# Taylor-feature attention with encoder keys and an expert-routed feed-forward network

A Trainium2 kernel in raw Bass, and a series of changes to it. Each change is traced through the code, then its result is given.

`attention` handles 16 sequences in eight rounds of two, and each round runs 16 steps, one per pair of heads. In a step the tensor engine writes scores into the two banks `S`, the scalar engine squares them, the vector engine adds a constant and masks them, and the tensor engine accumulates weighted values in `Y` and denominators in `DEN`. During round `i` the same queues also prepare round `i + 1`: layer norm, a transpose through `TR`, query and key projections through `PR`, and at the end the value projections that the scalar engine copies into `v`. The output projection and residual of round `i - 1` also pass through `TR`. Each engine runs its own queue, and counting semaphores whose targets are functions of `i` order the hand-overs of banks and buffers between them.

## The inputs

The reference program's inputs, by name, type and shape:

~~~text
L0_attn_x: float32 [16, 256, 128]
L0_attn_Wq: float32 [256, 128]
L0_attn_Wk: float32 [256, 128]
L0_attn_Wv: float32 [1024, 128]
L0_attn_Wk_enc: float32 [256, 128]
L0_attn_Wv_enc: float32 [1024, 128]
L0_attn_Wout: float32 [128, 1024]
L0_ffn_Wr: float32 [128, 8]
L0_ffn_W1: float32 [8, 128, 512]
L0_ffn_b1: float32 [8, 512]
L0_ffn_W2: float32 [8, 512, 128]
L0_ffn_b2: float32 [8, 128]
~~~

## The kernel

This version passes the check below. Parts that the changes do not touch are left out, as marked.

~~~python
from contextlib import ExitStack
import concourse.bass as bass
from concourse import mybir
F32 = mybir.dt.float32
BF16 = mybir.dt.bfloat16
F32R = mybir.dt.float32r
I32 = mybir.dt.int32
ALU = mybir.AluOpType
ACT = mybir.ActivationFunctionType
AX_X = mybir.AxisListType.X
P = 128
B, N, D = 16, 256, 128
T = B * N
C = T // P
E = 8
K = T * 2 // E
HID = 512
HC = HID // P
SL = K // P
ROW = D + E
H, FD, HD = 16, 16, 64
ENC = 64
PAIRS = H // 2
LN_EPS = 1e-5
Z_EPS = 1e-12
HEAD_SCALE = 1.0 / (2 * 4.0 ** 2) ** 0.5
HEAD_SHIFT = 0.25 / (2 * HEAD_SCALE)
HALF = 1.0 - HEAD_SHIFT ** 2
BITS = 30
UNROLL = 5
class Steps:
    def __init__(self, engine, sem, start=0):
        self.engine, self.sem, self.n = engine, sem, start
    def done(self, instruction):
        instruction.then_inc(self.sem, 1)
        self.n = self.n + 1
        return self.n
    def after(self, value=None):
        self.engine.wait_ge(self.sem, self.n if value is None else value)
def wait_unless_first(engine, sem, value):
    if not (isinstance(value, int) and value == 0):
        engine.wait_ge(sem, value)
def load_tokens(sp, xt, src, x_in):
    for i in range(4):
        part = slice(8 * i, 8 * i + 8)
        sp.dma_start(xt[:, part, :], src[:, part, :]).then_inc(x_in[i], 16)
def ffn_stage(nc, name, consts, weights, psum, x_acc, table, xt, x_in, mv=None, turn=None):
    acc = x_acc.rearrange("(c p) d -> p c d", p=P)
    QT = 4
    ident = consts["ident"]
    with ExitStack() as ctx:
        def sem(n):
            return ctx.enter_context(nc.semaphore(f"{name}_{n}"))
        def sb(n, shape, dt=F32):
            return ctx.enter_context(nc.sbuf_tensor(f"{name}_{n}", shape, dt))
        flat = C * E
        buf = {
            "rows": sb("rows", [P, C, ROW]), "rstd": sb("rstd", [P, C]), "std": sb("std", [P, C]),
            "tmp32": sb("tmp32", [P, 4, C]), "logitsT": sb("logitsT", [P, 2, 512]), "scores": sb("scores", [P, flat]),
            "work": sb("work", [P, 4, flat]), "sT": sb("sT", [P, flat]), "thr": sb("thr", [P, 1], I32),
            "cand": sb("cand", [P, 1], I32), "take": sb("take", [P, 1], I32), "cmp": sb("cmp", [P, flat]),
# ... lines 62 to 72 left out
            "y": [sb(f"y{u}", [P, SL, D]) for u in range(2)]}
        scores, xnT = buf["scores"], buf["hidden"][:, :, :].rearrange("p k t -> p (k t)")
        rstd, tmp32 = buf["rstd"], buf["tmp32"]
        if x_in:
# ... lines 77 to 135 left out
        def _(sp):
            def load_w1(e, u):
                sp.dma_start(weights["w1"][u][:, :], weights["w1_dram"][bass.ds(e, 1), :, :]
                             .rearrange("e d h -> d (e h)")).then_inc(w1_in[u], 16)
            for u in range(2):
# ... lines 141 to 154 left out
        def _(dve):
            own = Steps(dve, dve_step)
            rows = buf["rows"]
            if x_in:
# ... lines 159 to 163 left out
                for c in range(C):
                    last = own.done(nc.vector.bn_aggr(mv[:, c, :], stats[:, c, :]))
                own.after(last)
            var = mv[:, :, 1]
# ... lines 168 to 214 left out
            PER_BIT = 3
# ... lines 216 to 239 left out
            def ec(t):
                return t[:, :].rearrange("p (e c) -> p e c", e=E)
# ... lines 242 to 244 left out
            def ec_psum(t):
                return t.rearrange("p (e c) -> p e c", e=E)
            def earlier_tiles(mask):
                own.done(nc.vector.tensor_tensor_scan(work[:, 0, :], consts["restart"][:, :], mask[:, :], 0.0,
                                                      ALU.mult, ALU.add))
                own.after()
                return nc.vector.tensor_tensor(buf["before"][:, :], work[:, 0, :], mask[:, :], ALU.subtract)
# ... lines 252 to 279 left out
            PER_LIST = 2
# ... lines 281 to 299 left out
            def take_tokens(e, u):
                for half in range(2):
                    dve.wait_ge(tokT_psum, e * 2 + half + 1)
                    nc.vector.tensor_copy(buf["tokT"][:, 512 * half:512 * half + 512],
                                          psum[half][:, :]).then_inc(tokT_ready, 1)
                if not isinstance(e, int) or e >= 2:
                    dve.wait_ge(y_ready, e * 2 - 2)
                nc.vector.tensor_scalar(buf["gate"][u][:, :], buf["tok"][u][:, :, bass.ds(e + D, 1)]
                                        .rearrange("p j o -> p (j o)"), 0.5, None, ALU.mult).then_inc(gate_ready, 1)
# ... lines 309 to 332 left out
            def split_weights(names):
                for n in names:
                    whole, (high, low) = turn["whole"][n], turn["parts"][n]
                    own_split.done(nc.vector.tensor_copy(high[:, :], whole[:, :]))
                    own_split.after()
                    own_split.done(nc.vector.tensor_tensor(low[:, :], whole[:, :], high[:, :].bitcast(F32), ALU.subtract))
# ... lines 339 to 351 left out
        def _(act):
            act.wait_ge(var_ready, 1)
            nc.scalar.activation(buf["std"][:, :], tmp32[:, 1, :], ACT.Sqrt).then_inc(std_ready, 1)
            for i in range(C // QT):
                act.wait_ge(xnT_psum, i + 1)
                nc.scalar.copy(xnT[:, 512 * i:512 * i + 512], psum[i % 2][:, :]).then_inc(xnT_ready, 1)
                if i % 4 == 3:
                    act.wait_ge(logitsT_psum, i // 4 + 1)
                    nc.scalar.copy(buf["logitsT"][:, i // 4, :], logitsT[i // 4][:, :]).then_inc(logitsT_ready, 1)
            for half in range(2):
                act.wait_ge(shifted_ready, half + 1)
# ... lines 363 to 371 left out
            def expert(e):
                for n in range(2 * HC):
                    half, k = n // HC, n % HC
                    act.wait_ge(hidden_psum, e * (2 * HC) + (n + 1))
                    act.sem_inc(act_turn, 1)
                    nc.scalar.activation(buf["hidden"][:, k, 512 * half:512 * half + 512], hidden_bank[n % 3][:, :],
                                         ACT.Gelu, bias=weights["b1"][:, bass.ds(e * HC + k, 1)]
                                         ).then_inc(hidden_ready, 1)
# ... lines 380 to 383 left out
        def _(pe):
            def route(half):
                pe.wait_ge(xnT_ready, 4 * half + 4)
                for g in range(4):
                    i = 4 * half + g
                    mm = nc.tensor.matmul(logitsT[half][32 * g:32 * g + 32, :], weights["wr"][:, :],
                                          xnT[:, 512 * i:512 * i + 512], start=True, stop=True)
                mm.then_inc(logitsT_psum, 1)
            def turn_logits(half):
                pe.wait_ge(logitsT_ready, half + 1)
                bank = (psum[7], psum[4])[half]
                for q in range(4):
                    mm = nc.tensor.transpose(bank[:, P * q:P * q + P], buf["logitsT"][:, half, P * q:P * q + P],
                                             ident[:, :])
                mm.then_inc(logits_ready, 1)
# ... lines 399 to 439 left out
            def token_list(e):
                pe.wait_ge(onehot_ready, e * 3 + 3)
                for c in range(C):
                    mm = nc.tensor.matmul(list_psum, buf["hi_hot"][:, c, :], buf["lo_val"][:, c, :],
                                          start=(c == 0), stop=(c == C - 1))
                mm.then_inc(list_ready, 1)
            def turn_tokens(e, u):
                for half in range(2):
                    pe.wait_ge(gathered[u][half], (e - u) * (4 * SL) + 8 * SL)
                    for q in range(4):
                        mm = nc.tensor.transpose(psum[half][:, P * q:P * q + P], buf["tok"][u][:, 4 * half + q, 0:D],
                                                 ident[:, :])
                    mm.then_inc(tokT_psum, 1)
            def expert(e, u, lists, turns):
# ... lines 454 to 468 left out
                for half in range(2):
                    pe.wait_ge(hidden_ready, e * (2 * HC) + HC * (half + 1))
                    for q in range(4):
                        for k in range(HC):
                            mm = nc.tensor.matmul(psum[4 + half][:, P * q:P * q + P],
                                                  buf["hidden"][:, k, 512 * half + P * q:512 * half + P * q + P],
                                                  weights["w2"][:, bass.ds(e * HID + k * P, P)],
                                                  start=(k == 0), stop=(k == HC - 1))
                    mm.then_inc(y_psum, 1)
            def turn_weights(first, last):
                for i, (source, _, _) in enumerate(turn["blocks"]):
                    if first <= i < last:
                        if i >= 8 and i % 2 == 0:
                            pe.wait_ge(weights_ready, i // 2 - 3)
                        mm = nc.tensor.transpose(psum[i // 2 % 4][:, P * (i % 2):P * (i % 2) + P], source, ident[:, :])
                        if i % 2:
                            mm.then_inc(weights_turned, 1)
# ... lines 486 to 506 left out
        def _(pool):
# ... lines 508 to 514 left out
            def gather(e, u):
                pool.wait_ge(idx_ready, e + 1)
                if not isinstance(e, int) or e >= 2:
                    pool.wait_ge(gate_ready, e - 1)
                nc.gpsimd.tensor_copy(buf["gather_idx"][u][:, :], buf["idx"][:, bass.ds(e * SL, SL)]
                                      ).then_inc(gather_idx_ready, 1)
                pool.wait_ge(gather_idx_ready, e + 1)
                pool.sem_inc(pool_turn, 1)
                for j in range(SL):
                    nc.gpsimd.indirect_dma_start(
                        out=buf["tok"][u][:, j, :], out_offset=None, in_=table,
                        in_offset=bass.IndirectOffsetOnAxis(ap=buf["gather_idx"][u][:, j:j + 1], axis=0)
                    ).then_inc(gathered[u][2 * j // SL], 16)
            def expert(e, u, gathers):
                if gathers:
                    gather(e + 2, u)
                nc.gpsimd.tensor_copy(buf["scatter_idx"][u][:, :], buf["idx"][:, bass.ds(e * SL, SL)]
                                      ).then_inc(scatter_idx_ready, 1)
                pool.wait_ge(scatter_idx_ready, e + 1)
                wait_unless_first(pool, scattered, e * (16 * SL))
                for half in range(2):
                    pool.wait_ge(y_ready, e * 2 + half + 1)
                    pool.sem_inc(pool_turn, 1)
                    for j in range(4 * half, 4 * half + 4):
                        nc.gpsimd.indirect_dma_start(
                            out=x_acc, out_offset=bass.IndirectOffsetOnAxis(ap=buf["scatter_idx"][u][:, j:j + 1], axis=0),
                            in_=buf["y"][u][:, j, :], in_offset=None, compute_op=ALU.add).then_inc(scattered, 16)
            gather(0, 0)
# ... lines 543 to 551 left out
Q_PART = [0, 0, 1, 1, 0, 2, 1, 2]
K_PART = [0, 1, 0, 1, 2, 0, 2, 1]
SLOTS = len(Q_PART)
HALVES = 2
ROUNDS = B // HALVES
RT = HALVES * N
TILES = RT // P
KW = N + ENC
ROW_GROUP = 32
NCH = H * FD // P
STEPS = HALVES * PAIRS
LN_STEP, SQRT_STEP, TURN_STEP, QK_STEP = 0, 1, 3, 4
LAG = 2
INVERT_STEP = PAIRS + 4
OUT_STEP, RESIDUAL_STEP = (0, 7), (1, 8)
PART_PAIRS = [(0, 0), (0, 1), (1, 0)]
def attention(nc, psum, consts, wT, parts, x, x_new, x_new_mv, scratch):
    with ExitStack() as ctx:
        def sem(n):
            return ctx.enter_context(nc.semaphore(f"attn_{n}"))
        def sb(n, shape, dt=F32):
            return ctx.enter_context(nc.sbuf_tensor(f"attn_{n}", shape, dt))
        x_ln, xn, x_res = sb("x_ln", [P, TILES, D]), sb("xn", [P, TILES, D]), sb("x_res", [P, TILES, D])
        xnT = [sb(f"xnT_{part}", [D, RT], F32R) for part in ("high", "low")]
        xnT_enc = sb("xnT_enc", [D, HALVES, ENC])
        new_stats, new_mv = sb("new_stats", [P, 2, 6]), sb("new_mv", [P, 2, 2])
        stats, mv = sb("stats", [P, TILES, 6]), sb("mv", [P, TILES, 2])
        var, std = sb("var", [P, TILES]), sb("std", [P, TILES])
        ln_tmp, rstd = sb("ln_tmp", [P, 3, TILES]), sb("rstd", [P, TILES])
        q_parts = sb("q_parts", [P, 3, NCH, RT], BF16)
        k_parts = sb("k_parts", [P, 3, NCH, HALVES, KW], BF16)
        rest = [sb(f"rest{u}", [P, RT]) for u in range(2)]
        q_stack = [sb(f"q_stack{a}", [P, H, N], BF16) for a in range(HALVES)]
        k_stack = [sb(f"k_stack{a}", [P, H, KW], BF16) for a in range(HALVES)]
        v = sb("v", [P, TILES, H * HD])
        v_enc = sb("v_enc", [P, HALVES, PAIRS, P])
        att = [sb(f"att{u}", [P, 2, 4 * P]) for u in range(4)]
# ... lines 589 to 604 left out
        v_psum = sem("v_psum")
        v_ready = sem("v_ready")
        v_enc_ready = sem("v_enc_ready")
        scores_psum = sem("scores_psum")
        squares_ready = sem("squares_ready")
# ... lines 610 to 613 left out
        den_ready = sem("den_ready")
        z_ready = sem("z_ready")
        z_out = sem("z_out")
        z_wide_in = sem("z_wide_in")
        yT_ready = sem("yT_ready")
        out_psum = sem("out_psum")
        x_new_ready = sem("x_new_ready")
        x_out = sem("x_out")
        dve_step = sem("dve_step")
        dve_turn = sem("dve_turn")
        sp_turn = sem("sp_turn")
        pool_turn = sem("pool_turn")
        split_step = sem("split_step")
        stats_step = sem("stats_step")
        xnT_high_ready = sem("xnT_high_ready")
        v_enc_clear = sem("v_enc_clear")
        block = ctx.enter_context(nc.Block())
        S, DEN, Y, PR, TR = psum[0:2], psum[2], psum[3:5], psum[5:7], psum[7]
        VB = [TR, PR[0], PR[1]]
        NQK = 2 * NCH + 1
        LN_STEPS = 2 * TILES + 5
        VN = TILES * 2
        def x_round(i):
            return x[bass.ds(i * RT, RT), :].rearrange("(t p) d -> p t d", p=P)
        LATE, EARLY, ENC_KEYS = slice(0, P), slice(P, 3 * P), slice(3 * P, 4 * P)
        MASKED, WHOLE = slice(0, 2 * P), slice(2 * P, 4 * P)
        def qk_tile(j):
            bank = PR[j % 2]
            if j < NCH:
                return (lambda s: q_parts[:, s, j, :]), bank[:, :]
            if j < 2 * NCH:
                return ((lambda s: k_parts[:, s, j - NCH, :, 0:N]),
                        bank[:, :].rearrange("p (a n) -> p a n", a=HALVES))
            return ((lambda s: k_parts[:, s, :, :, N:KW].rearrange("p c a n -> p (c a) n")),
                    bank[:, 0:NCH * HALVES * ENC].rearrange("p (g n) -> p g n", n=ENC))
        @block.sync
        def _(sp):
            def load_ln(i):
                sp.dma_start(x_ln[:], x_round(i)).then_inc(x_ln_in, 16)
            def store_parts(i):
                sp.wait_ge(part1_ready, i * NQK + NQK)
                sp.wait_ge(parts_ready, i * NQK + NQK)
                sp.dma_start(q_dram.rearrange("s c p t -> p s c t"), q_parts[:]).then_inc(parts_out, 16)
                sp.dma_start(k_dram.rearrange("s c p t -> p s c t"),
                             k_parts[:].rearrange("p s c a w -> p s c (a w)")).then_inc(parts_out, 16)
                sp.wait_ge(parts_out, i * 32 + 32)
            def load_stack(a):
                for s in range(SLOTS):
                    sp.dma_start(q_stack[a][FD * s:FD * s + FD, :, :],
                                 q_dram[Q_PART[s]].rearrange("c (h f) t -> f (c h) t", f=FD)[:, :, N * a:N * a + N]
                                 ).then_inc(stack_in[a], 16)
                    sp.dma_start(k_stack[a][FD * s:FD * s + FD, :, :],
                                 k_dram[K_PART[s]].rearrange("c (h f) t -> f (c h) t", f=FD)[:, :, KW * a:KW * a + KW]
                                 ).then_inc(stack_in[a], 16)
            def load_res(i, a):
                sp.dma_start(x_res[:, 2 * a:2 * a + 2, :], x_round(i)[:, 2 * a:2 * a + 2, :]
                             ).then_inc(x_res_in[a], 16)
            def store_out(i, a):
                n = i * 2 + a
                sp.wait_ge(x_new_ready, n + 1)
                sp.sem_inc(sp_turn, 1)
                sp.dma_start(x_round(i)[:, 2 * a:2 * a + 2, :], x_new[:, bass.ds(i * TILES + 2 * a, 2), :]
                             ).then_inc(x_out, 16)
                sp.wait_ge(x_out, n * 16 + 16)
                sp.sem_inc(sp_turn, 1)
            def round_(i, first, more):
                if more:
                    sp.wait_ge(xn_ready, i * TILES + TILES)
                    sp.sem_inc(sp_turn, 1)
                    load_ln(i + 1)
                if not first:
                    for a in range(HALVES):
                        load_res(i - 1, a)
                    for a in range(HALVES):
                        store_out(i - 1, a)
                if more:
                    sp.wait_ge(stack_in[1], i * (32 * SLOTS) + 32 * SLOTS)
                    store_parts(i + 1)
                    for a in range(HALVES):
                        sp.wait_ge(scores_psum, i * (2 * STEPS) + STEPS * (a + 1))
                        load_stack(a)
# ... lines 695 to 707 left out
        def _(dve):
            def layernorm_a(i):
                own = Steps(dve, dve_step, i * LN_STEPS)
                dve.wait_ge(x_ln_in, i * 16 + 16)
                for t in range(TILES):
                    own.done(nc.vector.bn_stats(stats[:, t, :], x_ln[:, t, :]))
                own.after()
                dve.sem_inc(dve_turn, 1)
                for t in range(TILES):
                    own.done(nc.vector.bn_aggr(mv[:, t, :], stats[:, t, :]))
                own.after()
                nc.vector.tensor_scalar(var[:, :], mv[:, :, 1], LN_EPS, None, ALU.add).then_inc(var_ready, 1)
            def layernorm_b(i):
                own = Steps(dve, dve_step, i * LN_STEPS + 2 * TILES)
                dve.wait_ge(std_ready, i + 1)
                own.done(nc.vector.reciprocal(ln_tmp[:, 0, :], std[:, :]))
# ... lines 724 to 731 left out
                own.after()
                for t in range(TILES):
                    nc.vector.tensor_scalar(xn[:, t, :], x_ln[:, t, :], mv[:, t, 0:1], rstd[:, t:t + 1],
                                            ALU.subtract, ALU.mult).then_inc(xn_ready, 1)
            def split(i, j):
                own = Steps(dve, split_step, i * (2 * NQK) + 2 * j)
                tile, bank = qk_tile(j)
                dve.wait_ge(part1_ready, i * NQK + j + 1)
                r = rest[j % 2][:, 0:tile(0).shape[1] * (tile(0).shape[2] if len(tile(0).shape) == 3 else 1)]
                if len(tile(0).shape) == 3:
                    r = r.rearrange("p (a w) -> p a w", a=tile(0).shape[1])
                own.done(nc.vector.tensor_tensor(r, bank, tile(0), ALU.subtract))
                own.after()
                own.done(nc.vector.tensor_copy(tile(1), r))
                own.after()
                nc.vector.tensor_tensor(tile(2), r, tile(1), ALU.subtract).then_inc(parts_ready, 1)
            def mask(i, s):
                tile = att[s % 4]
                dve.wait_ge(squares_ready, i * (2 * STEPS) + 2 * s + 2)
                nc.vector.scalar_tensor_tensor(tile[:, :, MASKED], tile[:, :, MASKED], HALF,
                                               consts["causal"][:, :].unsqueeze(1).broadcast_to([P, 2, 2 * P]),
                                               ALU.add, ALU.mult).then_inc(att_ready, 1)
                nc.vector.tensor_scalar(tile[:, :, WHOLE], tile[:, :, WHOLE], HALF, None,
                                        ALU.add).then_inc(att_ready, 1)
            def invert(i, a):
                dve.wait_ge(den_ready, i * 2 + a + 1)
                nc.vector.reciprocal(z[a][:, :], den[a][:, :]).then_inc(z_ready, 1)
            def values_enc(i):
                for a in range(HALVES):
                    dve.wait_ge(v_psum, i * (VN + HALVES) + a + 1)
                    for w in range(2):
                        rows = slice(ENC * w, ENC * w + ENC)
                        nc.vector.tensor_copy(v_enc[rows, a, :, HD * w:HD * w + HD],
                                              PR[a][rows, :].rearrange("p (g e) -> p g e", e=HD)
                                              ).then_inc(v_enc_ready, 1)
            def residual(i, a):
                own = Steps(dve, stats_step, (i * 2 + a) * 5)
                tiles = x_new[:, bass.ds(i * TILES + 2 * a, 2), :]
                dve.wait_ge(x_res_in[a], i * 16 + 16)
                dve.wait_ge(out_psum, i * 2 + a + 1)
                dve.sem_inc(dve_turn, 1)
                nc.vector.tensor_tensor(tiles, TR[:, 0:2 * D].rearrange("p (t d) -> p t d", d=D),
                                        x_res[:, 2 * a:2 * a + 2, :], ALU.add).then_inc(x_new_ready, 1)
                dve.wait_ge(x_new_ready, i * 2 + a + 1)
                dve.sem_inc(dve_turn, 1)
                for t in range(2):
                    own.done(nc.vector.bn_stats(new_stats[:, t, :], x_new[:, bass.ds(i * TILES + (2 * a + t), 1), :]
                                                .rearrange("p o d -> p (o d)")))
                own.after()
                dve.sem_inc(dve_turn, 1)
                for t in range(2):
                    own.done(nc.vector.bn_aggr(new_mv[:, t, :], new_stats[:, t, :]))
                own.after()
                dve.sem_inc(dve_turn, 1)
                own.done(nc.vector.tensor_copy(x_new_mv[:, bass.ds(i * TILES + 2 * a, 2), :], new_mv[:]))
            def split_tokens(i):
                dve.wait_ge(xnT_high_ready, i + 1)
                nc.vector.tensor_tensor(xnT[1][:, :], TR[:, :], xnT[0][:, :].bitcast(F32), ALU.subtract
                                        ).then_inc(xnT_ready, 1)
            def round_(i, first, more):
                for s in range(STEPS):
                    mask(i, s)
                    if more and s == LN_STEP:
                        layernorm_a(i + 1)
                    if more and s == SQRT_STEP:
                        layernorm_b(i + 1)
                    if more and s == TURN_STEP:
                        split_tokens(i + 1)
                    if more and 0 <= s - QK_STEP < NQK:
                        split(i + 1, s - QK_STEP)
                    if s == INVERT_STEP:
                        invert(i, 0)
                    for a in range(HALVES):
                        if s == RESIDUAL_STEP[a] and not first:
                            residual(i - 1, a)
                if more:
                    dve.wait_ge(y_psum, i * STEPS + STEPS)
                    values_enc(i + 1)
                invert(i, 1)
# ... lines 811 to 824 left out
        def _(act):
            def square_root(i):
                act.wait_ge(var_ready, i + 1)
                nc.scalar.activation(std[:, :], var[:, :], ACT.Sqrt).then_inc(std_ready, 1)
            def turn(i):
                act.wait_ge(turned, i + 1)
                nc.scalar.copy(xnT_enc[:], TR[:, :].rearrange("d (a n) -> d a n", a=HALVES)[:, :, 0:ENC])
                nc.scalar.copy(xnT[0][:, :], TR[:, :]).then_inc(xnT_high_ready, 1)
            def first_part(i, j):
                tile, bank = qk_tile(j)
                act.wait_ge(qk_psum, i * NQK + j + 1)
                nc.scalar.copy(tile(0), bank).then_inc(part1_ready, 1)
            def square(i, s):
                n = i * (2 * STEPS) + 2 * s
                for w in range(2):
                    act.wait_ge(scores_psum, n + w + 1)
                    nc.scalar.activation(att[s % 4][:, w, :], S[w][:, :], ACT.Square, bias=HEAD_SHIFT,
                                         scale=HEAD_SCALE).then_inc(squares_ready, 1)
            def copy_y(i, s):
                act.wait_ge(y_psum, i * STEPS + s + 1)
                nc.scalar.copy(yT[s // PAIRS][:, s % PAIRS, :], Y[s % 2][:, 0:N]).then_inc(y_copied, 1)
            def denominators(i, a):
                act.wait_ge(den_psum, i * 2 + a + 1)
                nc.scalar.activation(den[a][:, :], DEN[:, 0:N], ACT.Identity, bias=Z_EPS).then_inc(den_ready, 1)
            def values(i):
                for m in range(VN):
                    act.wait_ge(v_psum, i * (VN + HALVES) + HALVES + m + 1)
                    nc.scalar.copy(v[:, m // 2, 512 * (m % 2):512 * (m % 2) + 512], VB[m % 3][:, :]
                                   ).then_inc(v_ready, 1)
            def round_(i, first, more):
                for s in range(STEPS):
                    square(i, s)
                    if s >= LAG:
                        copy_y(i, s - LAG)
                    if s == PAIRS + LAG - 1:
                        denominators(i, 0)
                    if more and s == LN_STEP:
                        square_root(i + 1)
                    if more and s == TURN_STEP:
                        turn(i + 1)
                    if more and 0 <= s - QK_STEP < NQK:
                        if s == QK_STEP:
                            act.wait_ge(parts_out, i * 32 + 32)
                        first_part(i + 1, s - QK_STEP)
                for s in range(STEPS - LAG, STEPS):
                    copy_y(i, s)
                denominators(i, 1)
                if more:
                    values(i + 1)
            square_root(0)
# ... lines 875 to 883 left out
        def _(pe):
            def turn(i):
                pe.wait_ge(xn_ready, i * TILES + TILES)
                for t in range(TILES):
                    mm = nc.tensor.transpose(TR[:, P * t:P * t + P], xn[:, t, :], consts["ident"][:, :])
                mm.then_inc(turned, 1)
            def project(i, j):
                if j >= 2:
                    pe.wait_ge(parts_ready, i * NQK + j - 1)
                bank = PR[j % 2]
                if j < 2 * NCH:
                    w, c = parts[("wq", "wk")[j // NCH]], j % NCH
                    for m, (k, l) in enumerate(PART_PAIRS):
                        mm = nc.tensor.matmul(bank[:, :], w[k][:, P * c:P * c + P], xnT[l][:, :], start=(m == 0),
                                              stop=(m == 2))
                else:
                    enc = [x[:, :].rearrange("d (a n) -> d a n", a=HALVES)[:, :, 0:ENC] for x in xnT]
                    for c in range(NCH):
                        for m, (k, l) in enumerate(PART_PAIRS):
                            mm = nc.tensor.matmul(bank[:, P * c:P * c + P], parts["wke"][k][:, P * c:P * c + P],
                                                  enc[l], start=(m == 0), stop=(m == 2))
                mm.then_inc(qk_psum, 1)
            def values_of_encoder(i):
                heads = wT["wve"][:, :].rearrange("d (g w e) -> d w g e", w=2, e=HD)
                for a in range(HALVES):
                    for w in range(2):
                        mm = nc.tensor.matmul(PR[a][ENC * w:ENC * w + ENC, :], xnT_enc[:, a, :],
                                              heads[:, w], start=True, stop=True)
                    mm.then_inc(v_psum, 1)
            def values(i):
                for m in range(VN):
                    t, w = m // 2, m % 2
                    if 1 <= m < 3:
                        pe.wait_ge(v_enc_ready, i * (2 * HALVES) + 2 * m)
                    elif m >= 3:
                        pe.wait_ge(v_ready, i * VN + m - 2)
                    for n, (k, l) in enumerate(PART_PAIRS):
                        mm = nc.tensor.matmul(VB[m % 3][:, :], xnT[k][:, P * t:P * t + P],
                                              parts["wv"][l][:, 512 * w:512 * w + 512], start=(n == 0), stop=(n == 2))
                    mm.then_inc(v_psum, 1)
            def scores(i, s):
                a, p = s // PAIRS, s % PAIRS
                if p == 0:
                    pe.wait_ge(stack_in[a], i * (32 * SLOTS) + 32 * SLOTS)
                for w in range(2):
                    h = 2 * p + w
                    if s >= 1:
                        pe.wait_ge(squares_ready, i * (2 * STEPS) + 2 * s + w - 1)
                    nc.tensor.matmul(S[w][:, LATE], k_stack[a][:, h, P:2 * P], q_stack[a][:, h, P:2 * P],
                                     start=True, stop=True)
                    nc.tensor.matmul(S[w][:, EARLY], k_stack[a][:, h, 0:P], q_stack[a][:, h, :],
                                     start=True, stop=True)
                    for x in range(2):
                        mm = nc.tensor.matmul(S[w][ENC * x:ENC * x + ENC, ENC_KEYS], k_stack[a][:, 2 * p + x, N:KW],
                                              q_stack[a][:, 2 * p + x, P * w:P * w + P], start=True, stop=True)
                    mm.then_inc(scores_psum, 1)
            def weighted(i, s):
                u, a, p = s % 2, s // PAIRS, s % PAIRS
                tile = att[s % 4]
                pe.wait_ge(att_ready, i * (2 * STEPS) + 2 * s + 2)
                if s == 0:
                    pe.wait_ge(v_ready, i * VN + VN)
                    pe.wait_ge(v_enc_ready, i * (2 * HALVES) + 2 * HALVES)
                if s >= 2:
                    pe.wait_ge(y_copied, i * STEPS + s - 1)
                for late in range(2):
                    for w in range(2):
                        h = 2 * p + w
                        nc.tensor.matmul(Y[u][HD * w:HD * w + HD, P * late:N], v[:, 2 * a + late, HD * h:HD * h + HD],
                                         tile[:, w, LATE if late else EARLY], start=(late == 0), stop=False,
                                         skip_group_check=True)
                nc.tensor.matmul(Y[u][:, 0:N], v_enc[:, a, p, :], tile[:, :, ENC_KEYS], start=False,
                                 stop=True, skip_group_check=True).then_inc(y_psum, 1)
            def denominators(i, s):
                a, j = s // PAIRS, s % PAIRS // 2
                for late in range(2):
                    for g in range(4):
                        tile = att[(s + g // 2) % 4]
                        nc.tensor.matmul(DEN[ROW_GROUP * g:ROW_GROUP * g + ROW_GROUP, P * late:N],
                                         consts["sum_rows"][:, j, :], tile[:, g % 2, LATE if late else EARLY],
                                         start=(j == 0 and late == 0), stop=False, skip_group_check=True)
                for g in range(4):
                    tile = att[(s + g // 2) % 4]
# ... lines 967 to 971 left out
            def project_out(i, a):
                pe.wait_ge(yT_ready, (i * 2 + a) * 2 + 2)
                for t in range(2):
                    for p in range(PAIRS):
                        mm = nc.tensor.matmul(TR[:, D * t:D * t + D], yT[a][:, p, P * t:P * t + P],
                                              wT["wout"][:, D * p:D * p + D], start=(p == 0), stop=(p == PAIRS - 1))
                mm.then_inc(out_psum, 1)
            def round_(i, first, more):
                for s in range(STEPS):
                    scores(i, s)
                    if s >= LAG:
                        weighted(i, s - LAG)
                    if s >= LAG and (s - LAG) % 2:
                        denominators(i, s - LAG - 1)
                    if more and s == TURN_STEP:
                        if not first:
                            pe.wait_ge(x_new_ready, i * 2 - 1)
                        turn(i + 1)
                    if more and 0 <= s - QK_STEP < NQK:
                        if s == QK_STEP:
                            pe.wait_ge(xnT_ready, i + 2)
                        project(i + 1, s - QK_STEP)
                    for a in range(HALVES):
                        if s == OUT_STEP[a] and not first:
                            if a == 0:
                                pe.wait_ge(v_ready, i * VN + VN - 1)
                            project_out(i - 1, a)
                weighted(i, STEPS - 2)
                if more:
                    pe.wait_ge(parts_ready, (i + 1) * NQK + NQK)
                    values_of_encoder(i + 1)
                weighted(i, STEPS - 1)
                denominators(i, STEPS - 2)
                if more:
                    values(i + 1)
            turn(0)
            pe.wait_ge(xnT_ready, 1)
            for j in range(NQK):
                project(0, j)
            pe.wait_ge(parts_ready, NQK)
            values_of_encoder(0)
            values(0)
            round_(0, True, True)
            with pe.Fori(1, ROUNDS - 1) as i:
# ... lines 1016 to 1021 left out
        def _(pool):
            nc.gpsimd.memset(v_enc[:], 0.0).then_inc(v_enc_clear, 1)
            def spread_z(i, a):
                n = i * 2 + a
                pool.wait_ge(z_ready, n + 1)
                pool.sem_inc(pool_turn, 1)
                for w in range(2):
                    for odd in range(2):
# ... lines 1030 to 1032 left out
                pool.wait_ge(z_out, n * 64 + 64)
                pool.sem_inc(pool_turn, 1)
                for w in range(2):
                    pool.dma_start(z_wide[HD * w:HD * w + HD, :],
                                 z_dram[w].rearrange("p n -> (p n)").unsqueeze(0).broadcast_to([HD, PAIRS * N])
                                 ).then_inc(z_wide_in, 16)
            def scale(i, a):
                pool.wait_ge(z_wide_in, (i * 2 + a) * 32 + 32)
                pool.wait_ge(y_copied, i * STEPS + PAIRS * (a + 1))
                for w in range(2):
                    part = yT[a][:, PAIRS // 2 * w:PAIRS // 2 * w + PAIRS // 2, :].rearrange("p g n -> p (g n)")
                    nc.gpsimd.tensor_tensor(part, part, z_wide[:, PAIRS // 2 * N * w:PAIRS // 2 * N * (w + 1)],
                                            ALU.mult).then_inc(yT_ready, 1)
# ... lines 1046 to 1050 left out
def make_constants(nc, consts, raw, psum, weights, stage, inputs, tokens, turn):
    with ExitStack() as ctx:
        def sem(n):
            return ctx.enter_context(nc.semaphore(f"setup_{n}"))
# ... lines 1055 to 1063 left out
        def _(sp):
            sp.dma_start(stage["b1"][:, :], inputs["b1"].rearrange("e (k p) -> (e k) p", p=P)).then_inc(b1_in, 16)
            load_tokens(sp, tokens[0], inputs["x"].rearrange("(c p) d -> p c d", p=P), tokens[1])
            sp.wait_ge(wr_clear, 1)
            sp.dma_start(weights["wr"][:, 0:E], inputs["wr"]).then_inc(weights["wr_in"], 16)
            for rows, source in turn["sources"]:
                sp.dma_start(rows, source).then_inc(turn["loaded"], 16)
            sp.dma_start(weights["w2"][:, :].rearrange("p (e k d) -> p e k d", e=E, k=HC),
                         inputs["w2"].rearrange("e (k p) d -> p e k d", p=P)).then_inc(weights["w2_in"], 16)
            sp.dma_start(weights["b2"][:, :], inputs["b2"].rearrange("e d -> (e d)").unsqueeze(0)
                         .broadcast_to([P, E * D])).then_inc(weights["b2_in"], 16)
        @block.gpsimd
        def _(pool):
            own = Steps(pool, pool_step)
            nc.gpsimd.memset(weights["wr"][:, :], 0.0).then_inc(wr_clear, 1)
            own.done(nc.gpsimd.memset(raw["ones"][:, :], 1.0))
# ... lines 1080 to 1091 left out
        def _(dve):
            own = Steps(dve, converted)
            dve.wait_ge(pool_step, 6)
            own.done(nc.vector.tensor_copy(consts["iota_f"][:, :], raw["column"][:, :]))
# ... lines 1096 to 1107 left out
            G = PAIRS // 2
# ... lines 1109 to 1125 left out
        def _(pe):
            pe.wait_ge(b1_in, 16)
            pe.wait_ge(masks_ready, 2)
            nc.tensor.transpose(psum[0][:, 0:E * HC], stage["b1"][:, :], consts["ident"][0:E * HC, 0:E * HC]
                                ).then_inc(b1T_psum, 1)
def build(nc, x, wq, wk, wv, wke, wve, wout, wr, w1, b1, w2, b2, out):
    with ExitStack() as ctx:
        def sb(name, shape, dt=F32):
            return ctx.enter_context(nc.sbuf_tensor(name, shape, dt))
        psum = [ctx.enter_context(nc.psum_tensor(f"bank{i}", [P, 512], F32)) for i in range(8)]
# ... lines 1136 to 1144 left out
        table = nc.dram_tensor("dispatch_table", [T, ROW], F32, kind="Internal").ap()
        q_dram = nc.dram_tensor("q_parts_dram", [3, NCH, P, RT], BF16, kind="Internal").ap()
        k_dram = nc.dram_tensor("k_parts_dram", [3, NCH, P, HALVES * KW], BF16, kind="Internal").ap()
        z_dram = nc.dram_tensor("z_dram", [2, PAIRS, N], F32, kind="Internal").ap()
# ... lines 1149 to 1151 left out
        weights.update({n: ctx.enter_context(nc.semaphore(n)) for n in ("wr_in", "w2_in", "b2_in")})
        x_flat = x.rearrange("b n d -> (b n) d")
        out_flat = out.rearrange("b n d -> (b n) d")
        with ExitStack() as first:
            def raw_sb(name, shape, dt=F32):
                return first.enter_context(nc.sbuf_tensor(name, shape, dt))
# ... lines 1158 to 1162 left out
            tokens = (raw_sb("first_tokens", [P, C, D]),
                      [first.enter_context(nc.semaphore(f"first_tokens_in{i}")) for i in range(4)])
            whole = {n: raw_sb(f"{n}T", [D, parts[n][0].shape[1]]) for n in parts}
            turn = {"whole": whole, "parts": parts, "sources": [], "blocks": [], "loaded": first.enter_context(nc.semaphore("attn_weights_in"))}
# ... lines 1167 to 1181 left out
_INS = ['L0_attn_x', 'L0_attn_Wq', 'L0_attn_Wk', 'L0_attn_Wv', 'L0_attn_Wk_enc', 'L0_attn_Wv_enc', 'L0_attn_Wout',
        'L0_ffn_Wr', 'L0_ffn_W1', 'L0_ffn_b1', 'L0_ffn_W2', 'L0_ffn_b2']
_OUTS = [((16, 256, 128), 'float32')]
def kernel(**inputs):
# ... lines 1186 to 1191 left out
    for name in _INS:
        a = _np.ascontiguousarray(inputs[name])
        arrays[f"in_{name}_dram"] = a
        args.append(nc.dram_tensor(f"in_{name}_dram", a.shape, _mybir.dt.from_np(a.dtype), kind="ExternalInput").ap())
    for i, (shape, dtype) in enumerate(_OUTS):
        dt = _mybir.dt.from_np(_np.dtype(dtype))
        args.append(nc.dram_tensor(f"out_{i}_dram", shape, dt, kind="ExternalOutput").ap())
# ... lines 1199 to 1203 left out
~~~

## The check

Each version is built for the chip and then run in the instruction-level simulator with its race detector on. The run must end, and the outputs must be finite and agree with the reference within bounds. A version can fail by a data race (a PSUM bank conflict among them), a semaphore race, a deadlock, NaN or inf, wrong values, a read of memory that it has not written, or a refusal by the build. The simulator fills memory that was never written with NaN and refuses most reads of bytes that still belong to an earlier tile.

## Change 1, to the kernel above

~~~diff
--- before.py
+++ after.py
@@ -40,6 +40,7 @@
 def wait_unless_first(engine, sem, value):
     if not (isinstance(value, int) and value == 0):
         engine.wait_ge(sem, value)
+STAGES = 2
 def load_tokens(sp, xt, src, x_in):
     for i in range(4):
         part = slice(8 * i, 8 * i + 8)
@@ -629,7 +630,6 @@
         v_enc_clear = sem("v_enc_clear")
         block = ctx.enter_context(nc.Block())
         S, DEN, Y, PR, TR = psum[0:2], psum[2], psum[3:5], psum[5:7], psum[7]
-        VB = [TR, PR[0], PR[1]]
         NQK = 2 * NCH + 1
         LN_STEPS = 2 * TILES + 5
         VN = TILES * 2
@@ -849,7 +849,7 @@
             def values(i):
                 for m in range(VN):
                     act.wait_ge(v_psum, i * (VN + HALVES) + HALVES + m + 1)
-                    nc.scalar.copy(v[:, m // 2, 512 * (m % 2):512 * (m % 2) + 512], VB[m % 3][:, :]
+                    nc.scalar.copy(v[:, m // 2, 512 * (m % 2):512 * (m % 2) + 512], PR[m % 2][:, :]
                                    ).then_inc(v_ready, 1)
             def round_(i, first, more):
                 for s in range(STEPS):
@@ -913,12 +913,12 @@
             def values(i):
                 for m in range(VN):
                     t, w = m // 2, m % 2
-                    if 1 <= m < 3:
-                        pe.wait_ge(v_enc_ready, i * (2 * HALVES) + 2 * m)
-                    elif m >= 3:
-                        pe.wait_ge(v_ready, i * VN + m - 2)
+                    if t == 0:
+                        pe.wait_ge(v_enc_ready, i * (2 * HALVES) + 2 * w + 2)
+                    else:
+                        pe.wait_ge(v_ready, i * VN + m - 1)
                     for n, (k, l) in enumerate(PART_PAIRS):
-                        mm = nc.tensor.matmul(VB[m % 3][:, :], xnT[k][:, P * t:P * t + P],
+                        mm = nc.tensor.matmul(PR[m % 2][:, :], xnT[k][:, P * t:P * t + P],
                                               parts["wv"][l][:, 512 * w:512 * w + 512], start=(n == 0), stop=(n == 2))
                     mm.then_inc(v_psum, 1)
             def scores(i, s):
@@ -993,8 +993,6 @@
                         project(i + 1, s - QK_STEP)
                     for a in range(HALVES):
                         if s == OUT_STEP[a] and not first:
-                            if a == 0:
-                                pe.wait_ge(v_ready, i * VN + VN - 1)
                             project_out(i - 1, a)
                 weighted(i, STEPS - 2)
                 if more:
~~~

The change moves the value projections and their copies from the three banks of `VB` to `PR[m % 2]`, resets the waits in `values` accordingly, drops the `v_ready` wait before `project_out`, and adds a constant `STAGES`. Two things are to be checked: whether each `PR` bank has been read out before `values` overwrites it, and whether every read of `TR` has finished before `project_out` writes it.

`values_enc` raises `v_enc_ready` by two after reading `PR[0]` and by two more after reading `PR[1]`. Projection 0 writes `PR[0]` after `i * (2 * HALVES)` + 2, and projection 1 writes `PR[1]` after + 4. From `m` = 2 on the wait is `i * VN + m - 1`, reached when copy `m - 2`, the last reader of `PR[m % 2]`, is done. After that, `weighted(i, 0)` at step 2 waits for all eight copies, and `project` takes the banks at step 4. Every bank is read out before it is overwritten.

In `attention`, `TR` is now read by the scalar engine's `turn`, by `split_tokens` and by `residual`. `split_tokens` follows `xnT_high_ready`, raised by the second of two copies on a strict FIFO queue, and raises `xnT_ready`, which the tensor engine awaits at step 4. `residual` runs at steps 1 and 8 and waits on its own `x_new_ready` before `mask(i, 2)` and `mask(i, 9)`; `weighted` awaits their `att_ready` at steps 4 and 11. So `project_out` at step 7 and at the next step 0 finds `TR` free.

Verdict: it passes the check.

Result: the version passed the check.

## Change 2, to the kernel above

~~~diff
--- before.py
+++ after.py
@@ -765,7 +765,7 @@
                                               PR[a][rows, :].rearrange("p (g e) -> p g e", e=HD)
                                               ).then_inc(v_enc_ready, 1)
             def residual(i, a):
-                own = Steps(dve, stats_step, (i * 2 + a) * 5)
+                own = Steps(dve, stats_step, (i * 2 + a) * 4)
                 tiles = x_new[:, bass.ds(i * TILES + 2 * a, 2), :]
                 dve.wait_ge(x_res_in[a], i * 16 + 16)
                 dve.wait_ge(out_psum, i * 2 + a + 1)
@@ -780,10 +780,8 @@
                 own.after()
                 dve.sem_inc(dve_turn, 1)
                 for t in range(2):
-                    own.done(nc.vector.bn_aggr(new_mv[:, t, :], new_stats[:, t, :]))
-                own.after()
-                dve.sem_inc(dve_turn, 1)
-                own.done(nc.vector.tensor_copy(x_new_mv[:, bass.ds(i * TILES + 2 * a, 2), :], new_mv[:]))
+                    own.done(nc.vector.bn_aggr(x_new_mv[:, bass.ds(i * TILES + (2 * a + t), 1), :]
+                                               .rearrange("p o d -> p (o d)"), new_stats[:, t, :]))
             def split_tokens(i):
                 dve.wait_ge(xnT_high_ready, i + 1)
                 nc.vector.tensor_tensor(xnT[1][:, :], TR[:, :], xnT[0][:, :].bitcast(F32), ALU.subtract
~~~

The change has `residual` write its `bn_aggr` results straight into `x_new_mv`, dropping `new_mv`'s copy, one wait and one `dve_turn` increment, and counts four `stats_step` increments per call. Two things are to be checked: whether every `stats_step` wait matches the increments made before it, and whether `new_stats` has been read by `bn_aggr` before the next `residual` overwrites it.

Each `residual` call now makes four `stats_step` increments: two from `bn_stats` and two from `bn_aggr`. Call `n = i * 2 + a` starts its count at `4 * n`, which is what the `n` calls before it left. Its one remaining `own.after()` stands behind the two `bn_stats`, so it asks for `4 * n + 2`: 2 for the first call, 6 for the second, 54 for `residual(6, 1)`. That is exactly the number of increments issued by then, so the wait can be met, and only when both statistics are written.

The next call overwrites `new_stats` with `bn_stats`. Before that it issues its `tensor_tensor` add and waits for `x_new_ready` from that add. The Trainium skill, "PSUM — Partial Sum Buffer", gives VectorE a strict FIFO queue, so the earlier call's `bn_aggr` passes through the one datapath ahead of the add, and has read `new_stats` before the add completes.

The destination agrees too: `t` = 0 and 1 write rows `i * TILES + 2 * a` and the one after it, the two rows that the removed copy filled.

Verdict: it passes the check.

Result: the version passed the check.

## Change 3, on top of change 1

~~~diff
--- before.py
+++ after.py
@@ -40,7 +40,6 @@
 def wait_unless_first(engine, sem, value):
     if not (isinstance(value, int) and value == 0):
         engine.wait_ge(sem, value)
-STAGES = 2
 def load_tokens(sp, xt, src, x_in):
     for i in range(4):
         part = slice(8 * i, 8 * i + 8)
@@ -630,6 +629,7 @@
         v_enc_clear = sem("v_enc_clear")
         block = ctx.enter_context(nc.Block())
         S, DEN, Y, PR, TR = psum[0:2], psum[2], psum[3:5], psum[5:7], psum[7]
+        VB = [TR, PR[0], PR[1]]
         NQK = 2 * NCH + 1
         LN_STEPS = 2 * TILES + 5
         VN = TILES * 2
@@ -993,6 +993,8 @@
                         project(i + 1, s - QK_STEP)
                     for a in range(HALVES):
                         if s == OUT_STEP[a] and not first:
+                            if a == 0:
+                                pe.wait_ge(v_ready, i * VN + VN - 1)
                             project_out(i - 1, a)
                 weighted(i, STEPS - 2)
                 if more:
~~~

The change defines the list `VB` again, restores the tensor engine's `v_ready` wait before the first `project_out` of a round, and removes the constant `STAGES`. Two things are to be checked: whether `v_ready` can reach `i * VN + VN - 1` without work that the tensor engine issues after that wait, and whether both `values` functions name the same bank for each `m`.

For `i` = 1 to 7 the wait asks for `i * VN + 7`, the increment of copy 6 in `values(i)`. That copy needs `v_psum` at `i * 10 + 9`, from projection 6. The tensor engine issues `values(i)` as the last call of round `i - 1`, ahead of this wait at step 0 of round `i`. Projections 0 and 1 need `v_enc_ready`; `values_enc` needs `y_psum` at `(i - 1) * 16 + 16`, raised by `weighted(i - 1, 15)`, also issued earlier. Later projections need only earlier copies. Nothing behind the wait is required, so it is met.

The matmul writes `PR[m % 2]` and the scalar copy reads `PR[m % 2]`, so both name one bank for every `m`. The line `VB = [TR, PR[0], PR[1]]` lists existing banks and allocates nothing. Reuse is ordered: `m` = 0 and 1 wait for `v_enc_ready` + 2 and + 4, and each later `m` waits for copy `m - 2` of its bank. Neither `values` touches `TR`, so `project_out` shares no bank with those copies, and the wait adds only order.

Verdict: it passes the check.

Result: the version passed the check.
